# Rescheduling of GpSimd hand-over work between stages, of the first expert-routing preparation, and of the expert residual and statistics steps

A Trainium2 kernel in raw Bass, reviewed for correctness before it was run.

## The reference

~~~python
import numpy as np
import jax
import jax.numpy as jnp
def _softmax(x, axis=-1):
    return jax.nn.softmax(x, axis=axis)
def _gelu(x):
    return jax.nn.gelu(x, approximate=True)
def _silu(x):
    return jax.nn.silu(x)
def _sigmoid(x):
    return jax.nn.sigmoid(x)
def _layernorm(x, axis=-1, eps=1e-05):
    m = jnp.mean(x, axis=axis, keepdims=True)
    v = jnp.var(x, axis=axis, keepdims=True)
    return (x - m) / jnp.sqrt(v + eps)
def _scatter_add(tgt, idx, src, axis=0):
    return tgt.at[idx].add(src)
def _segment_sum(src, seg, n):
    return jax.ops.segment_sum(src, seg, n)
kernel_name = 'mk_flamingo_gated_d2_seqx_r8_eeee47'
def setup_inputs(seed: int=0):
    np.random.seed(seed)
    _w = jnp.asarray
    def _rec_inputs():
        import jax
        import jax.numpy as jnp
        _rk = jax.random.key(seed)
        x = -0.000125 + 0.9999 * jax.random.normal(jax.random.fold_in(_rk, 1), (16, 128, 128), jnp.float32)
        _lenS = 128 - jax.random.randint(jax.random.fold_in(_rk, 7), (16,), 0, max(1, 128 // 4) + 1, jnp.int32)
        _lenS2 = 77 - jax.random.randint(jax.random.fold_in(_rk, 8), (16,), 0, max(1, 77 // 4) + 1, jnp.int32)
        _ctx_768P = jax.random.normal(jax.random.fold_in(_rk, 11), (16, 16, 96), jnp.float32)
        _ctx_768c = jax.random.dirichlet(jax.random.fold_in(_rk, 511), 0.3 * jnp.ones((16,), jnp.float32), (16, 77))
        _ctx_768t = jnp.einsum('bsk,bkd->bsd', _ctx_768c, _ctx_768P)
        _ctx_768t = _ctx_768t * jax.lax.rsqrt(jnp.mean(jnp.square(_ctx_768t)) + 1e-12) * 0.953939
        ctx_768 = 0.00272024 + 0.999456 * (_ctx_768t + 0.3 * jax.random.normal(jax.random.fold_in(_rk, 611), (16, 77, 96), jnp.float32))
        _validS = jnp.arange(128)[None, :] < _lenS[:, None]
        _validS2 = jnp.arange(77)[None, :] < _lenS2[:, None]
        _causal = jnp.tril(jnp.ones((128, 128), dtype=bool))
        mask_BxS_bk0 = jnp.logical_not(jnp.broadcast_to(_validS[:, :], (16, 128)))
        _g = jax.random.normal(jax.random.fold_in(_rk, 9001), (2, 2), jnp.float32)
        _g = jnp.sign(_g) * jnp.maximum(jnp.abs(_g), 1.0) + (_g == 0) * 1.0
        g_xattn = _g[0]
        g_ffn = _g[1]
        return (x, ctx_768, mask_BxS_bk0, g_xattn, g_ffn)
    x, ctx_768, mask_BxS_bk0, g_xattn, g_ffn = _rec_inputs()
    def _L0_xattn_setup():
        import jax, jax.numpy as jnp
        import numpy as np
        N_HEADS = 16
        DIM_EMBED = 128
        DIM_CROSS = 96
        DIM_HEAD = DIM_EMBED // N_HEADS
        key = jax.random.key(seed)
        ks = jax.random.split(key, 10)
        B, Sq, Sk = (8, 512, 77)
        s_e = 1.0 / np.sqrt(DIM_EMBED)
        s_c = 1.0 / np.sqrt(DIM_CROSS)
        return {'x': jax.random.normal(ks[0], (B, Sq, DIM_EMBED), jnp.float32), 'y': jax.random.normal(ks[1], (B, Sk, DIM_CROSS), jnp.float32), 'wq': jax.random.normal(ks[2], (DIM_EMBED, DIM_EMBED), jnp.float32) * s_e, 'bq': jax.random.normal(ks[3], (DIM_EMBED,), jnp.float32) * 0.01, 'wk': jax.random.normal(ks[4], (DIM_CROSS, DIM_EMBED), jnp.float32) * s_c, 'bk': jax.random.normal(ks[5], (DIM_EMBED,), jnp.float32) * 0.01, 'wv': jax.random.normal(ks[6], (DIM_CROSS, DIM_EMBED), jnp.float32) * s_c, 'bv': jax.random.normal(ks[7], (DIM_EMBED,), jnp.float32) * 0.01, 'wo': jax.random.normal(ks[8], (DIM_EMBED, DIM_EMBED), jnp.float32) * s_e, 'bo': jax.random.normal(ks[9], (DIM_EMBED,), jnp.float32) * 0.01}
    _L0_xattn_all = _L0_xattn_setup()
    _L0_xattn_in = {k: v for k, v in _L0_xattn_all.items() if k in ('wq', 'bq', 'wk', 'bk', 'wv', 'bv', 'wo', 'bo')}
    del _L0_xattn_all
    def _L0_ffn_setup():
        import jax, jax.numpy as jnp
        import numpy as np
        HIDDEN = 128
        INTER = 256
        NUM_EXPERTS = 8
        TOPK = 2
        STD = 0.02
        key = jax.random.key(seed)
        k1, k2, k3, k4 = jax.random.split(key, 4)
        return {'hidden_states': jax.random.normal(k1, (1, 256, HIDDEN), dtype=jnp.float32), 'w1': jax.random.normal(k2, (NUM_EXPERTS, 2 * INTER, HIDDEN), dtype=jnp.float32) * STD, 'w2': jax.random.normal(k3, (NUM_EXPERTS, HIDDEN, INTER), dtype=jnp.float32) * STD, 'router_w': jax.random.normal(k4, (NUM_EXPERTS, HIDDEN), dtype=jnp.float32) * STD}
    _L0_ffn_all = _L0_ffn_setup()
    _L0_ffn_in = {k: v for k, v in _L0_ffn_all.items() if k in ('w1', 'w2', 'router_w')}
    del _L0_ffn_all
    def _L1_xattn_setup():
        import jax, jax.numpy as jnp
        import numpy as np
        NUM_HEADS = 16
        key = jax.random.key(seed)
        k1, k2, k3, k4, k5 = jax.random.split(key, 5)
        B, N, C = (4, 256, 128)
        N2, Cy = (128, 96)
        x = jax.random.normal(k1, (B, N, C), dtype=jnp.float32)
        y = jax.random.normal(k2, (B, N2, Cy), dtype=jnp.float32)
        pad_mask = jax.random.randint(k3, (B, N), 0, 2).astype(jnp.bool_)
        Wq = jax.random.normal(k4, (C, C), dtype=jnp.float32) * C ** (-0.5)
        Wkv = jax.random.normal(k5, (2 * C, Cy), dtype=jnp.float32) * Cy ** (-0.5)
        return {'x': x, 'y': y, 'pad_mask': pad_mask, 'Wq': Wq, 'Wkv': Wkv}
    _L1_xattn_all = _L1_xattn_setup()
    _L1_xattn_in = {k: v for k, v in _L1_xattn_all.items() if k in ('Wq', 'Wkv')}
    del _L1_xattn_all
    def _L1_ffn_setup():
        import jax, jax.numpy as jnp
        import numpy as np
        DIM = 128
        def _reference_tuple_inner(x, W_r, W_k, W_v, mu_r, mu_k):
            B, T, C = x.shape
            x_prev = jnp.concatenate([jnp.zeros((B, 1, C), x.dtype), x[:, :-1, :]], axis=1)
            xr = mu_r * x + (1.0 - mu_r) * x_prev
            xk = mu_k * x + (1.0 - mu_k) * x_prev
            r = jax.nn.sigmoid(jnp.einsum('btc,dc->btd', xr, W_r))
            k = jnp.einsum('btc,dc->btd', xk, W_k)
            k_act = jnp.square(jax.nn.relu(k))
            out = r * jnp.einsum('btc,dc->btd', k_act, W_v)
            new_state = x[:, -1, :]
            return (out, new_state)
        key = jax.random.key(seed)
        ks = jax.random.split(key, 6)
        B, T, C = (8, 256, DIM)
        x = jax.random.normal(ks[0], (B, T, C), dtype=jnp.float32)
        s = 1.0 / np.sqrt(C)
        W_r = jax.random.uniform(ks[1], (C, C), jnp.float32, -s, s)
        W_k = jax.random.uniform(ks[2], (C, C), jnp.float32, -s, s)
        W_v = jax.random.uniform(ks[3], (C, C), jnp.float32, -s, s)
        mu_r = jax.random.uniform(ks[4], (C,), jnp.float32)
        mu_k = jax.random.uniform(ks[5], (C,), jnp.float32)
        return {'x': x, 'W_r': W_r, 'W_k': W_k, 'W_v': W_v, 'mu_r': mu_r, 'mu_k': mu_k}
    _L1_ffn_all = _L1_ffn_setup()
    _L1_ffn_in = {k: v for k, v in _L1_ffn_all.items() if k in ('W_r', 'W_k', 'W_v', 'mu_r', 'mu_k')}
    del _L1_ffn_all
    return {'x': x, 'ctx_768': ctx_768, 'mask_BxS_bk0': mask_BxS_bk0, 'g_xattn': g_xattn, 'g_ffn': g_ffn, 'L0_xattn_wq': _L0_xattn_in['wq'], 'L0_xattn_bq': _L0_xattn_in['bq'], 'L0_xattn_wk': _L0_xattn_in['wk'], 'L0_xattn_bk': _L0_xattn_in['bk'], 'L0_xattn_wv': _L0_xattn_in['wv'], 'L0_xattn_bv': _L0_xattn_in['bv'], 'L0_xattn_wo': _L0_xattn_in['wo'], 'L0_xattn_bo': _L0_xattn_in['bo'], 'L0_ffn_w1': _L0_ffn_in['w1'], 'L0_ffn_w2': _L0_ffn_in['w2'], 'L0_ffn_router_w': _L0_ffn_in['router_w'], 'L1_xattn_Wq': _L1_xattn_in['Wq'], 'L1_xattn_Wkv': _L1_xattn_in['Wkv'], 'L1_ffn_W_r': _L1_ffn_in['W_r'], 'L1_ffn_W_k': _L1_ffn_in['W_k'], 'L1_ffn_W_v': _L1_ffn_in['W_v'], 'L1_ffn_mu_r': _L1_ffn_in['mu_r'], 'L1_ffn_mu_k': _L1_ffn_in['mu_k']}
def reference(x, ctx_768, mask_BxS_bk0, g_xattn, g_ffn, L0_xattn_wq, L0_xattn_bq, L0_xattn_wk, L0_xattn_bk, L0_xattn_wv, L0_xattn_bv, L0_xattn_wo, L0_xattn_bo, L0_ffn_w1, L0_ffn_w2, L0_ffn_router_w, L1_xattn_Wq, L1_xattn_Wkv, L1_ffn_W_r, L1_ffn_W_k, L1_ffn_W_v, L1_ffn_mu_r, L1_ffn_mu_k):
    import jax
    import jax.numpy as jnp
    def _L0_xattn_ref(x, y, wq, bq, wk, bk, wv, bv, wo, bo):
        import jax, jax.numpy as jnp
        import numpy as np
        N_HEADS = 16
        DIM_EMBED = 128
        DIM_CROSS = 96
        DIM_HEAD = DIM_EMBED // N_HEADS
        B, Sq, E = x.shape
        H, D = (N_HEADS, DIM_HEAD)
        q = (x @ wq + bq).reshape(B, Sq, H, D).transpose(0, 2, 1, 3)
        k = (y @ wk + bk).reshape(B, -1, H, D).transpose(0, 2, 1, 3)
        v = (y @ wv + bv).reshape(B, -1, H, D).transpose(0, 2, 1, 3)
        scores = jnp.einsum('bhqd,bhkd->bhqk', q, k) / jnp.sqrt(jnp.asarray(D, x.dtype))
        attn = jax.nn.softmax(scores, axis=-1)
        out = jnp.einsum('bhqk,bhkd->bhqd', attn, v)
        out = out.transpose(0, 2, 1, 3).reshape(B, Sq, E)
        return out @ wo + bo
    def _L0_ffn_ref(hidden_states, w1, w2, router_w):
        import jax, jax.numpy as jnp
        import numpy as np
        HIDDEN = 128
        INTER = 256
        NUM_EXPERTS = 8
        TOPK = 2
        STD = 0.02
        orig_shape = hidden_states.shape
        dtype = hidden_states.dtype
        x = hidden_states.reshape(-1, orig_shape[-1])
        E = w1.shape[0]
        gating = x @ router_w.T
        probs = jax.nn.softmax(gating.astype(jnp.float32), axis=-1)
        topk_w, sel = jax.lax.top_k(probs, TOPK)
        topk_w = topk_w.astype(dtype)
        combine = (jax.nn.one_hot(sel, E, dtype=dtype) * topk_w[..., None]).sum(axis=1)
        h = jnp.einsum('td,eid->tei', x, w1)
        gate = jax.nn.silu(h[..., :INTER])
        y = h[..., INTER:] * gate
        out = jnp.einsum('tei,ehi,te->th', y, w2, combine)
        return out.reshape(orig_shape)
    def _L1_xattn_ref(x, y, pad_mask, Wq, Wkv):
        import jax, jax.numpy as jnp
        import numpy as np
        NUM_HEADS = 16
        B, N, C = x.shape
        N2 = y.shape[1]
        H = NUM_HEADS
        d = C // H
        scale = d ** (-0.5)
        q = (x @ Wq.T).reshape(B, N, H, d).transpose(0, 2, 1, 3)
        kv = (y @ Wkv.T).reshape(B, N2, 2, H, d).transpose(2, 0, 3, 1, 4)
        k, v = (kv[0], kv[1])
        attn = jnp.einsum('bhnd,bhmd->bhnm', q * scale, k)
        attn = jnp.where(pad_mask[:, None, :, None], attn, jnp.float32(-1000000000.0))
        attn = jax.nn.softmax(attn, axis=-1)
        out = jnp.einsum('bhnm,bhmd->bhnd', attn, v)
        return out.transpose(0, 2, 1, 3).reshape(B, N, C)
    def _L1_ffn_ref(x, W_r, W_k, W_v, mu_r, mu_k):
        import jax, jax.numpy as jnp
        import numpy as np
        DIM = 128
        def _reference_tuple_inner(x, W_r, W_k, W_v, mu_r, mu_k):
            B, T, C = x.shape
            x_prev = jnp.concatenate([jnp.zeros((B, 1, C), x.dtype), x[:, :-1, :]], axis=1)
            xr = mu_r * x + (1.0 - mu_r) * x_prev
            xk = mu_k * x + (1.0 - mu_k) * x_prev
            r = jax.nn.sigmoid(jnp.einsum('btc,dc->btd', xr, W_r))
            k = jnp.einsum('btc,dc->btd', xk, W_k)
            k_act = jnp.square(jax.nn.relu(k))
            out = r * jnp.einsum('btc,dc->btd', k_act, W_v)
            new_state = x[:, -1, :]
            return (out, new_state)
        return _reference_tuple_inner(x, W_r, W_k, W_v, mu_r, mu_k)[0]
    x = x + jnp.tanh(g_xattn[0]) * _L0_xattn_ref(_layernorm(x, axis=-1), ctx_768, L0_xattn_wq, L0_xattn_bq, L0_xattn_wk, L0_xattn_bk, L0_xattn_wv, L0_xattn_bv, L0_xattn_wo, L0_xattn_bo)
    x = x + jnp.tanh(g_ffn[0]) * _L0_ffn_ref(_layernorm(x, axis=-1), L0_ffn_w1, L0_ffn_w2, L0_ffn_router_w)
    x = x + jnp.tanh(g_xattn[1]) * _L1_xattn_ref(_layernorm(x, axis=-1), ctx_768, mask_BxS_bk0, L1_xattn_Wq, L1_xattn_Wkv)
    x = x + jnp.tanh(g_ffn[1]) * _L1_ffn_ref(_layernorm(x, axis=-1), L1_ffn_W_r, L1_ffn_W_k, L1_ffn_W_v, L1_ffn_mu_r, L1_ffn_mu_k)
    return x
_drawn_inputs = setup_inputs
def setup_inputs(seed=0):
    import zlib
    import numpy as np
    out = dict(_drawn_inputs(seed))
    spreads = {'g_ffn': (-1.0, 0.6)}
    factors = {'L0_xattn_bq': 8.0,
     'L0_xattn_bk': 64.0,
     'L0_xattn_bv': 8.0,
     'L0_xattn_bo': 7.837,
     'L0_ffn_w1': 8.0,
     'L0_ffn_w2': 8.0,
     'L0_ffn_router_w': 8.0,
     'L1_ffn_W_r': 3.77,
     'L1_ffn_mu_r': 26.313,
     'L1_ffn_mu_k': 2.727}
    for name, (base, spread) in spreads.items():
        noise = np.random.default_rng([zlib.crc32(name.encode()), seed]).standard_normal(out[name].shape)
        drawn = base * np.exp(spread * noise) if base else spread * noise
        out[name] = jnp.asarray(drawn.astype(out[name].dtype))
    for name, factor in factors.items():
        out[name] = (out[name] * factor).astype(out[name].dtype)
    return out
~~~

## The kernel before

This version passed the check below.

Parts that the change does not touch are left out, as marked.

~~~python
from contextlib import ExitStack
from types import SimpleNamespace
import concourse.bass as bass
from concourse import mybir
F32 = mybir.dt.float32
F32R = mybir.dt.float32r
U8 = mybir.dt.uint8
ALU = mybir.AluOpType
ACT = mybir.ActivationFunctionType
AX = mybir.AxisListType
P = 128
KM = 64
KR = 16
LN_EPS = 1e-5
def flamingo_kernel(nc, x, ctx_768, mask_BxS_bk0, g_xattn, g_ffn, wq0, bq0, wk0, bk0, wv0, bv0, wo0, bo0,
                    w1, w2, router_w, wq1, wkv1, w_r, w_k, w_v, mu_r, mu_k, out):
    B, S, D = x.shape
    _, S2, DC = ctx_768.shape
    E, I2, _ = w1.shape
    I = I2 // 2
    H = 16
    DH = D // H
    SCALE = float(DH) ** -0.5
    NR = S2 - KM
    MAIN, REST = H * KM, H * KR
    COLS = MAIN + REST
    CH = COLS // P
    RG = P // 32
    HG = H // RG
    CM = MAIN // P
    NQ = B // 4
    assert S == P and D == P and H * DH == P and 0 < NR <= KR and B % 4 == 0 and E == 8 and I == 2 * P
    with ExitStack() as ctx:
        def sb(name, shape, dt=F32, stack=ctx):
            return stack.enter_context(nc.sbuf_tensor(name, shape, dt))
        def sem(name, stack=ctx):
            return stack.enter_context(nc.semaphore(name))
        bank = [ctx.enter_context(nc.psum_tensor(f"bank{i}", [P, 512], F32)) for i in range(4)]
        scores_ps = ctx.enter_context(nc.psum_tensor("scores_ps", [P, 4 * 512], F32))
        def pbank(i):
            return bank[i][:, :] if i < 4 else scores_ps[:, (i - 4) * 512:(i - 3) * 512]
        xs = sb("xs", [P, B, D])
        mean = sb("mean", [P, B])
# ... lines 44 to 93 left out
        STATS_STEPS = 7
# ... lines 95 to 114 left out
        def attention(layer, experts_rstd=None):
            def s_(name):
                return sem(f"{name}{layer}")
            xn_ready = s_("xn_ready")
            bias_added = s_("bias_added")
# ... lines 120 to 155 left out
            GROUPS = [(bank[2], 0, range(0, CM, 2)), (bank[3], 0, range(1, CM, 2)), (bank[0], 2 * P, range(CM, CH))]
            def t_after(t, n):
                return not isinstance(t, int) or t >= n
            sc = scores_ps[:].rearrange("p (g c) -> p g c", g=RG)[:, :, 0:HG * S2].rearrange(
                "p g (h k) -> p g h k", h=HG)
            def pr_main(u):
                return pr[:, u, 0:MAIN].rearrange("p (g h k) -> p g h k", g=RG, h=HG)
            def pr_rest(u):
                return pr[:, u, MAIN:COLS].rearrange("p (g h k) -> p g h k", g=RG, h=HG)[:, :, :, 0:NR]
            def parts(u):
                return pr_rest(u), pr_main(u)[:, 0:RG // 2], pr_main(u)[:, RG // 2:RG]
            def score_parts():
                return sc[:, :, :, KM:S2], sc[:, 0:RG // 2, :, 0:KM], sc[:, RG // 2:RG, :, 0:KM]
            def max_parts(u):
                m = mx[:, u, :].rearrange("p (g h) -> p g h", g=RG)
                return m, m[:, 0:RG // 2], m[:, RG // 2:RG]
            def slots(eng, body, after):
                for t in range(4):
                    body(t // 2, t % 2, t)
                with eng.Fori(2, B // 2 - 1) as g:
                    for u in range(2):
                        body(g, u, 2 * g + u)
                for t in range(B - 2, B + 3):
                    body(t // 2, t % 2, t)
                    after(t)
            def stage(t, k):
                return not isinstance(t, int) or k <= t < B + k
            def build_keys(pool, g, u):
                pool.tensor_tensor(
                    kbd[:, u, :].rearrange("p (h k) -> p h k", h=H),
                    tile_kT[:, g, u, :].unsqueeze(1).to_broadcast([P, H, S2]),
                    head_mask[:].unsqueeze(2).to_broadcast([P, H, S2]), ALU.mult).then_inc(kbd_ready, 1)
            def build_values(pool, g, u):
                v = tile_vc[:, g, u, :, layer, :]
                pool.tensor_tensor(
                    vbd[:, u, 0:CM * 32].rearrange("p (j a w) -> p j a w", j=RG, w=2 * DH)[:, :, 0:4:3, :],
                    v[:, 0, :].rearrange("p (j a w) -> p j a w", j=RG, w=2 * DH),
                    main_mask[:].unsqueeze(1).unsqueeze(1).to_broadcast([P, RG, 2, 2 * DH]), ALU.mult
                ).then_inc(vbd_ready, 1)
                pool.tensor_tensor(
                    vbd[:, u, CM * 32:(CM + RG) * 32].rearrange("p (c h d) -> p c h d", c=2, h=8),
                    v[:, 1, :].rearrange("p (c h d) -> p c h d", c=2, h=8),
                    rest_mask[:].unsqueeze(1).unsqueeze(3).to_broadcast([P, 2, 8, DH]), ALU.mult
                ).then_inc(vbd_ready, 1)
            def build_first(pool):
                for u in range(2):
                    build_keys(pool, 0, u)
                    build_values(pool, 0, u)
            def gpsimd(pool, meanwhile):
                def body(g, u, t):
                    if stage(t, 3):
                        xt = tile_xs[:, g - 2 + u, 1 - u, :]
                        pool.wait_ge(out_read, t - 2)
                        if layer == 0:
                            pool.wait_ge(bias_added, t - 2)
                        pool.tensor_tensor(xt, xt, tmp[:, 1 - u, :], ALU.add).then_inc(res_done, 1)
                    if stage(t, 0):
                        if layer == 0:
                            pool.wait_ge(xn_ready, t + 1)
                            pool.tensor_tensor(tile_xs[:, g, u, :], tile_xs[:, g, u, :], bias_bc[:],
                                               ALU.add).then_inc(bias_added, 1)
                        if stage(t, 2):
                            pool.wait_ge(pv_done, t - 1)
                            build_values(pool, g, u)
                    if stage(t, 1) and stage(t, -1):
                        pool.wait_ge(scored, 2 * t)
                        build_keys(pool, g + u, 1 - u)
                def after(t):
                    if t == B - 2:
                        pool.wait_ge(stats_step, STATS_STEPS)
                        rstd_tiles(pool, rstd_ready, 0, 4)
                    if t == B:
                        for lo in range(4, B - 4, 4):
                            rstd_tiles(pool, rstd_ready, lo, lo + 4)
                slots(pool, body, after)
                meanwhile()
                pool.wait_ge(stats_step, 2 * STATS_STEPS)
                rstd_tiles(pool, rstd_ready, B - 4, B)
            def tensor(pe, before, scores_free, after):
                def transpose_chunks(u, n):
                    ps, c0, chunks = GROUPS[n]
                    for i, c in enumerate(chunks):
                        mm = pe.transpose(ps[:, c0 + P * i:c0 + P * i + P], pr[:, u, P * c:P * c + P], ident[:])
                    mm.then_inc(pT_done, 1)
                def body(g, u, t):
                    if stage(t, 0):
                        pe.wait_ge(xn_ready, t + 1)
                        if stage(t, 3):
                            pe.wait_ge(pT_ready, 3 * (t - 2))
                            if layer == 0:
                                pe.wait_ge(rT_ready, t - 2)
                        if stage(t, 1) and layer == 1:
                            pe.wait_ge(q_ready, t)
                        pe.transpose(xn_ps, xn[:, u, :], ident[:]).then_inc(xnT_done, 1)
                    if stage(t, 2):
                        pe.wait_ge(exp_done, 3 * (t - 1))
                        if stage(t, 3):
                            pe.wait_ge(pT_ready, 3 * (t - 2))
                        transpose_chunks(u, 0)
                    if stage(t, 0):
                        pe.wait_ge(xnT_ready, t + 1)
# ... lines 257 to 304 left out
            def scalar(act, before, after):
# ... lines 306 to 346 left out
                slots(act, body, after)
            def normalise(dve, g, u, t):
                factor = tile_rstd if layer == 0 else tile_rstd_valid
                if layer == 1 and isinstance(t, int) and t == 3:
                    dve.wait_ge(experts_rstd, NQ)
                dve.tensor_scalar(xn[:, u, :], tile_xs[:, g, u, :], tile_mean[:, g, u:u + 1],
                                  factor[:, g, u:u + 1], ALU.subtract, ALU.mult).then_inc(xn_ready, 1)
            def vector(dve, after):
                def max_half(t, v, half):
                    dve.wait_ge(scored, 2 * (t - 1) + half + 1)
# ... lines 357 to 363 left out
                def body(g, u, t):
# ... lines 365 to 397 left out
                    if stage(t, -1) and stage(t, 0):
                        if stage(t, 1):
                            dve.wait_ge(xnT_done, t)
                        normalise(dve, g + u, v, t + 1)
                    if stage(t, 1):
                        dve.wait_ge(exp_done, 3 * (t - 1) + 1)
                        dve.tensor_reduce(smr[:, v, :].rearrange("p (g h) -> p g h", g=RG), pr_rest(v), AX.X,
                                          ALU.add).then_inc(part_sum, 1)
                    if stage(t, 2) and layer == 0:
                        dve.wait_ge(pv_done, t - 1)
                        dve.wait_ge(rT_ready, t - 1)
                        dve.tensor_tensor(oT[:, u, :], o_ps, rT[:, u, :], ALU.mult).then_inc(oT_ready, 1)
                    if stage(t, 3):
                        statistics(g, u, t)
                    if stage(t, 1):
                        dve.wait_ge(exp_done, 3 * t)
                        dve.tensor_reduce(smm[:, v, :].rearrange("p (g h) -> p g h", g=RG), pr_main(v), AX.X,
                                          ALU.add).then_inc(part_sum, 1)
                def after_vector(t):
                    if t == B - 2:
                        dve.wait_ge(stats, B - 4)
                        join_tiles(dve, stats_step, 0, 0, B - 4)
                    after(t)
                slots(dve, body, after_vector)
                dve.wait_ge(stats, B)
                join_tiles(dve, stats_step, STATS_STEPS, B - 4, B)
            return SimpleNamespace(build_first=build_first, normalise=normalise, gpsimd=gpsimd, tensor=tensor, scalar=scalar, vector=vector,
                                   xnT_done=xnT_done, q_done=q_done, q_ready=q_ready, scored=scored, shifted=shifted,
                                   pT_ready=pT_ready, rT_ready=rT_ready, pv_done=pv_done, vbd_ready=vbd_ready, oT_ready=oT_ready,
                                   out_read=out_read, res_done=res_done, rstd_ready=rstd_ready)
        experts_rstd = sem("experts_rstd")
        att0, att1 = attention(0), attention(1, experts_rstd)
        with ExitStack() as su:
            yrep = sb("yrep", [DC, B, 2, P], stack=su)
            w1_sb = sb("w1_sb", [P, E, 4, P], stack=su)
            wk01 = sb("wk01", [DC, 2, D], stack=su)
            wv01 = sb("wv01", [DC, 2, D], stack=su)
            w2_sb = sb("w2_sb", [P, E, I], stack=su)
            wq1_sb = sb("wq1_sb", [P, D], stack=su)
            wkv_sb = sb("wkv_sb", [P, 2, DC], stack=su)
            ffn_sb = sb("ffn_sb", [P, 3, D], stack=su)
            router_sb = sb("router_sb", [E, D], stack=su)
            wo_sb = sb("wo_sb", [P, D], stack=su)
            bk_col = sb("bk_col", [P, 1], stack=su)
            bv_col = sb("bv_col", [P, 1], stack=su)
            bo_row = sb("bo_row", [1, D], stack=su)
            bo_tg = sb("bo_tg", [1, D], stack=su)
            ones_row = sb("ones_row", [1, P], stack=su)
            g_sb = sb("g_sb", [P, 4], stack=su)
            mask_u8 = sb("mask_u8", [B, P], U8, stack=su)
            yT = pr[0:DC, 0, 0:B * S2].rearrange("p (b k) -> p b k", b=B)
            mask_f = tmp[0:B, 0, :]
# ... lines 450 to 481 left out
            SMALL = 19
            YG = [range(0, 6), range(6, 12), range(12, B)]
            with nc.Block() as block:
                @block.sync
                def _(sp):
# ... lines 487 to 503 left out
                    for pair in range(E // 2):
# ... lines 505 to 507 left out
                        sp.dma_start(w2_sb[:, es], w2[es].rearrange("e h i -> h e i")).then_inc(w_loaded[pair], 16)
                @block.gpsimd
                def _(pool):
                    pool.memset(ident[:], 0.0).then_inc(zeroed, 1)
# ... lines 512 to 530 left out
                        n += 1
                        pool.wait_ge(masks_step, n)
                        pool.affine_select(out=mask[:], in_=mask[:], compare_op=ALU.is_ge, fill=0.0, base=step - 1,
                                           pattern=[[-s, c] for s, c in pat], channel_multiplier=-1
                                           ).then_inc(masks_step, 1)
                        n += 1
                    pool.affine_select(out=tri[:], in_=tri[:], compare_op=ALU.is_gt, fill=0.0, base=0,
                                       pattern=[[1, E], [-1, E]], channel_multiplier=0)
                    for base in (0, -E):
                        pool.affine_select(out=sel_f, in_=sel_f, compare_op=ALU.not_equal, fill=1.0, base=base,
                                           pattern=[[-1, E], [0, P]], channel_multiplier=1).then_inc(masks_step, 1)
                        n += 1
                        pool.wait_ge(masks_step, n)
                    pool.tensor_copy(sel[:], sel_f)
                    pool.memset(combT[:].bitcast(F32), 0.0)
                    pool.memset(vbd[:], 0.0).then_inc(vbd_zeroed, 1)
                    pool.wait_ge(yrep_ready, 2)
                    pool.wait_ge(k_done, 6)
                    pool.memset(pr[:], 0.0)
                    pool.wait_ge(stats_step, STATS_STEPS)
                    rstd_tiles(pool, setup_rstd, 0, B)
                    pool.wait_ge(k_copied, 6)
                    pool.wait_ge(v_copied_act, 1)
                    pool.wait_ge(v_copied_dve, 1)
                    pool.wait_ge(vbd_zeroed, 1)
                    att0.build_first(pool)
                @block.tensor
                def _(pe):
                    pe.wait_ge(ident_ready, 1)
                    pe.wait_ge(y_loaded, 16)
                    for n, group in enumerate(YG):
                        for i, b in enumerate(group):
                            mm = pe.transpose(pbank(n)[0:DC, i * S2:(i + 1) * S2], y_sb[:, b, :], ident[0:S2, 0:S2])
                        mm.then_inc(yT_done, 1)
                    pe.wait_ge(small_loaded, 16 * SMALL)
                    pe.wait_ge(mask_float, 1)
                    pe.transpose(pbank(3)[:, 0:128], wq1_sb[:], ident[:])
                    for i in range(2):
                        pe.transpose(pbank(3)[0:DC, 128 + 128 * i:256 + 128 * i], wkv_sb[:, i, :], ident[:])
                    pe.transpose(pbank(3)[:, 384:384 + B], mask_f, ident[0:B, 0:B])
                    pe.transpose(pbank(3)[:, 400:400 + E], router_sb[:], ident[0:E, 0:E]).then_inc(small_T, 1)
                    for i in range(3):
                        mm = pe.transpose(pbank(4)[:, 128 * i:128 * i + 128], ffn_sb[:, i, :], ident[:])
                    mm.then_inc(small_T, 1)
                    pe.wait_ge(yT_copied, 3)
                    pe.wait_ge(small_copied, 2)
                    n = 0
                    for layer in range(2):
                        for group in YG:
                            if n >= 3:
                                pe.wait_ge(k_copied, n - 2)
# ... lines 582 to 612 left out
                def _(act):
# ... lines 614 to 643 left out
                    for n in range(3 * E // 2):
                        pair, g = n // 3, n % 3
                        act.wait_ge(wT_done, n + 1)
                        act.copy(w1h[:, 2 * pair + g, :] if g < 2 else
                                 w2h[:, 2 * pair:2 * pair + 2].rearrange("p e k d -> p (e k d)"),
                                 pbank(3 + n % 2)).then_inc(wT_high, 1)
                @block.vector
                def _(dve):
                    dve.wait_ge(small_loaded, 16 * SMALL)
# ... lines 653 to 683 left out
        UNITS = 2 * E
        LAG = 3
        HEAD = 6
# ... lines 687 to 706 left out
        def experts():
            xn_ready = sem("m_xn_ready")
            xT_done = sem("m_xT_done")
            xT_high = sem("m_xT_high")
            xT_low = sem("m_xT_low")
            lgT_done = sem("m_lgT_done")
            lgT_ready = sem("m_lgT_ready")
            routed = sem("m_routed")
            route_step = sem("m_route_step")
            exp_ready = sem("m_exp_ready")
            comb_ready = sem("m_comb_ready")
            combT_done = sem("m_combT_done")
            combT_ready = sem("m_combT_ready")
            h_done = sem("m_h_done")
            silu_done = sem("m_silu_done")
            up_done = sem("m_up_done")
            weight_spread = sem("m_weight_spread")
            y_done = sem("m_y_done")
            y_high = sem("m_y_high")
            y_low = sem("m_y_low")
            down_done = sem("m_down_done")
            oT_ready = sem("m_oT_ready")
            o_done = sem("m_o_done")
            res_done = sem("m_res_done")
            stats = sem("m_stats")
            stats_step = sem("m_stats_step")
            powered = sem("m_powered")
            STEPS = 13
            PIECES = [range(0, 1), range(1, 5), range(5, 8), range(8, 11)]
            cb_ps, row_ps, mo_ps, col_ps = pbank(4), pbank(5), pbank(6), pbank(7)
            q_xs = xs[:].rearrange("p (q i) d -> p q i d", i=4)
            q_mean = mean[:].rearrange("p (q i) -> p q i", i=4)
            q_veps = veps[:].rearrange("p (q i) -> p q i", i=4)
            q_st = st[:].rearrange("p s (q i) -> p q s i", i=4)
            q_valid = valid[:].rearrange("p (q i) -> p q i", i=4)
            q_rstd_valid = rstd_valid[:].rearrange("p (q i) -> p q i", i=4)
            q_rstd = rstd[:].rearrange("p (q i) -> p q i", i=4)
            q_bns = bns[:].rearrange("p (q i) a s -> p q i a s", i=4)
            def gate_ps(j):
                return pbank(2 * (j % 2))
            def up_ps(j):
                return pbank(2 * (j % 2) + 1)
            def program(eng, unit, prepare, finish, meanwhile=lambda: None):
                for j in range(HEAD):
                    unit(0, j, j)
                with eng.Fori(0, NQ - 1) as q:
                    for j in range(HEAD, UNITS):
                        unit(q, j, q * UNITS + j)
                        prepare(q + 1, j - HEAD)
                    for j in range(HEAD):
                        unit(q + 1, j, q * UNITS + UNITS + j)
                        if j == 0:
                            prepare(q + 1, 10)
                        finish(q, j)
                for j in range(HEAD, UNITS):
                    unit(NQ - 1, j, (NQ - 1) * UNITS + j)
                meanwhile()
                for j in range(HEAD):
                    finish(NQ - 1, j)
            def prepare_first(prepare, t):
                if t >= B - 1:
                    for piece in PIECES[t - B + 1]:
                        prepare(0, piece)
            def tensor(pe):
                def inner(q, j, n):
                    e, half = j // 2, j % 2
                    if not (isinstance(n, int) and n < 2):
                        pe.wait_ge(up_done, n - 1)
                    if j == 0:
                        pe.wait_ge(xT_low, q + 1)
                    for ps, off in ((gate_ps(j), half * P), (up_ps(j), I + half * P)):
                        wh, wl = w1h[:, e, off:off + P], w1l[:, e, off:off + P]
                        pe.matmul(ps, wl, xTh[:, q, :], start=True, stop=False)
                        pe.matmul(ps, wh, xTl[:, q, :], start=False, stop=False)
                        mm = pe.matmul(ps, wh, xTh[:, q, :], start=False, stop=True)
                    mm.then_inc(h_done, 1)
                def spread(q, j, n):
                    if not (isinstance(n, int) and n < 2):
# ... lines 785 to 798 left out
                def unit(q, j, n):
# ... lines 800 to 804 left out
                    if j % 2 == 0:
                        spread(q, j, n)
                def prepare(g, piece):
                    if piece == 1:
                        if isinstance(g, int):
                            pe.wait_ge(att0.shifted, 3 * B)
                        pe.wait_ge(xn_ready, 4 * g + 4)
                        if not isinstance(g, int):
# ... lines 813 to 843 left out
                def run():
                    pe.wait_ge(att0.pT_ready, 3 * B)
                    pe.wait_ge(att0.rT_ready, B)
                    pe.wait_ge(att0.oT_ready, B)
                    pe.wait_ge(att0.out_read, B)
                    program(pe, unit, prepare, finish)
                return lambda t: prepare_first(prepare, t), run
            def scalar(act):
                def high(j, n):
# ... lines 853 to 856 left out
                def unit(q, j, n):
                    act.wait_ge(h_done, n + 1)
                    act.activation(sg[:, j % 2, :], gate_ps(j), ACT.Silu).then_inc(silu_done, 1)
                    if not (isinstance(n, int) and n == 0):
                        high((j - 1) % UNITS, n - 1)
                def prepare(g, piece):
                    if piece == 1:
                        act.wait_ge(xT_done, g + 1)
# ... lines 865 to 880 left out
                def run():
                    load_functions(act, ACT.Silu)
                    act.wait_ge(att0.pv_done, B)
                    program(act, unit, prepare, finish)
                return lambda t: prepare_first(prepare, t), run
            def gpsimd(pool):
                def unit(q, j, n):
                    pool.wait_ge(y_high, n + 1)
                    pool.tensor_tensor(yl[:, j % 4, :], yv[:, j % 2, :], yh[:, j % 4, :].bitcast(F32),
                                       ALU.subtract).then_inc(y_low, 1)
                def prepare(g, piece):
                    pass
                def finish(q, j):
                    if j == 5:
# ... lines 895 to 898 left out
                        pool.tensor_tensor(q_rstd_valid[:, q, :], q_rstd[:, q, :], q_valid[:, q, :], ALU.mult
                                           ).then_inc(experts_rstd, 1)
                program(pool, unit, prepare, finish)
            def vector(dve):
                def unit(q, j, n):
# ... lines 904 to 910 left out
                    dve.tensor_tensor(yv[:, u, :], au[:, u, :], cb_ps, ALU.mult).then_inc(y_done, 1)
                def prepare(g, piece):
                    def step(k, ins):
                        ins.then_inc(route_step, 1)
# ... lines 915 to 917 left out
                    if piece == 0:
                        if isinstance(g, int):
                            dve.wait_ge(att0.q_done, B)
                        dve.wait_ge(att0.rstd_ready, g + 1)
                        for i in range(4):
                            dve.tensor_scalar(xm[:, i, :], q_xs[:, g, i, :], q_mean[:, g, i:i + 1],
# ... lines 924 to 929 left out
                        dve.wait_ge(routed, g + 1)
                        step(1, dve.tensor_copy(lg[:], col_ps.rearrange("p (i e) -> p i e", i=4)[:, :, 0:E]))
                        step(2, dve.tensor_reduce(lm[:], lg[:], AX.X, ALU.max))
                        step(3, dve.tensor_tensor(ex[:], lg[:], lm[:].unsqueeze(2).to_broadcast([P, 4, E]),
                                                  ALU.subtract))
                    if piece == 6:
                        dve.tensor_tensor(gt[:], other, mine, ALU.is_gt)
                        step(4, dve.tensor_tensor(ge[:], other, mine, ALU.is_equal))
                        step(5, dve.tensor_tensor(ge[:], ge[:], tri[:].unsqueeze(1).to_broadcast([P, 4, E, E]),
                                                  ALU.mult))
                    if piece == 7:
                        step(6, dve.tensor_tensor(gt[:], gt[:], ge[:], ALU.add))
                        step(7, dve.tensor_reduce(rank[:], gt[:], AX.X, ALU.add))
                        step(8, dve.tensor_scalar(rank[:], rank[:], 2.0, tg[:, 2:3], ALU.is_lt, ALU.mult))
                        dve.wait_ge(exp_ready, g + 1)
                        step(9, dve.tensor_reduce(es[:], ex[:], AX.X, ALU.add))
                    if piece == 8:
                        step(10, dve.reciprocal(er[:], es[:]))
                        step(11, dve.tensor_tensor(comb[:], ex[:], er[:].unsqueeze(2).to_broadcast([P, 4, E]),
                                                   ALU.mult))
                        step(12, dve.tensor_tensor(comb[:], comb[:], rank[:], ALU.mult))
                        step(13, dve.tensor_copy(comb2[:, :, 0:E].bitcast(F32R), comb[:]))
                        dve.tensor_tensor(comb2[:, :, E:2 * E], comb[:], comb2[:, :, 0:E], ALU.subtract
                                          ).then_inc(comb_ready, 1)
                def finish(q, j):
                    if j == 4:
                        dve.wait_ge(o_done, q + 1)
                        dve.tensor_tensor(q_xs[:, q], q_xs[:, q], col_ps.rearrange("p (i d) -> p i d", i=4),
                                          ALU.add).then_inc(res_done, 1)
                        dve.wait_ge(res_done, q + 1)
                        dve.wait_ge(silu_done, UNITS)
                        for i in range(4):
                            dve.bn_stats(q_bns[:, q, i].rearrange("p a s -> p (a s)"), q_xs[:, q, i, :]).then_inc(stats, 1)
                        dve.wait_ge(stats, 4 * q + 4)
                        join_stats(dve, stats_step, STATS_STEPS * q, q_bns[:, q], q_mean[:, q, :], q_st[:, q],
                                   q_veps[:, q, :])
                return (lambda t: prepare_first(prepare, t),
                        lambda meanwhile: program(dve, unit, prepare, finish, meanwhile))
            return SimpleNamespace(tensor=tensor, scalar=scalar, gpsimd=gpsimd, vector=vector, xT_done=xT_done,
                                   up_done=up_done, y_done=y_done, combT_ready=combT_ready, oT_ready=oT_ready,
                                   o_done=o_done, res_done=res_done)
        def channel_mixing():
            room = vc[:].rearrange("p b a l d -> p (b a l d)").rearrange("p (n u t) -> p n u t", u=2, t=512)
            xn_f = au[:].rearrange("p u (i d) -> p u i d", i=4)
            xk, xr, rs, kr, kk, ov = (room[:, i] for i in range(6))
            prev_k, prev_r = (room[:, i].rearrange("p u (i t) -> p u i t", i=4) for i in (6, 7))
            cleared = sem("f_cleared")
            xn_ready = sem("f_xn_ready")
            xT_done = sem("f_xT_done")
            prev_ready = sem("f_prev_ready")
            mix_ready = sem("f_mix_ready")
            k_done = sem("f_k_done")
            r_done = sem("f_r_done")
            relu_ready = sem("f_relu_ready")
            sigmoid_ready = sem("f_sigmoid_ready")
            kk_ready = sem("f_kk_ready")
            v_done = sem("f_v_done")
            ov_ready = sem("f_ov_ready")
            o_done = sem("f_o_done")
            res_done = sem("f_res_done")
            xT_ps, k_ps, r_ps = (lambda n: pbank(n % 2)), (lambda n: pbank(2 + n % 2)), (lambda n: pbank(4 + n % 2))
            v_ps, o_ps = pbank(6), pbank(7)
            def gpsimd(pool):
                pool.memset(prev_k[:, :, :, 0:1], 0.0).then_inc(cleared, 1)
                pool.memset(prev_r[:, :, :, 0:1], 0.0).then_inc(cleared, 1)
            def vector(dve):
                def normalise(n):
                    if n >= 2:
                        dve.wait_ge(xT_done, n - 1)
                    dve.wait_ge(att1.rstd_ready, n + 1)
                    for i in range(4):
                        b = 4 * n + i
# ... lines 1002 to 1030 left out
                def first(t):
                    if t == B + 1:
                        normalise(0)
                def run():
                    dve.wait_ge(att1.vbd_ready, 2 * B)
                    for n in range(NQ + 1):
                        if n < NQ:
                            mix(n)
                        if n + 1 < NQ:
                            normalise(n + 1)
                        if n >= 1:
                            gate(n - 1)
                        if n < NQ:
                            square(n)
                        if n >= 1:
                            residual(n - 1)
                return first, run
            def tensor(pe):
                def transpose_in(n):
                    pe.wait_ge(xn_ready, 4 * n + 4)
# ... lines 1051 to 1070 left out
                def transpose_out(n):
# ... lines 1072 to 1076 left out
                    mm.then_inc(o_done, 1)
                pe.wait_ge(att1.pT_ready, 3 * B)
                pe.wait_ge(att1.oT_ready, B)
                pe.wait_ge(att1.out_read, B)
                pe.wait_ge(att1.shifted, 3 * B)
                transpose_in(0)
                for n in range(NQ + 1):
# ... lines 1084 to 1101 left out
                before(0)
                for n in range(NQ):
                    u = n % 2
                    act.wait_ge(k_done, n + 1)
                    if n >= 2:
                        act.wait_ge(kk_ready, n - 1)
                    act.activation(kr[:, u, :], k_ps(n), ACT.Relu).then_inc(relu_ready, 1)
                    if n + 1 < NQ:
                        before(n + 1)
                    act.wait_ge(r_done, n + 1)
                    if n >= 2:
                        act.wait_ge(ov_ready, n - 1)
                    act.activation(rs[:, u, :], r_ps(n), ACT.Sigmoid).then_inc(sigmoid_ready, 1)
            def sync(sp):
                for n in range(NQ):
                    sp.wait_ge(res_done, n + 1)
                    sp.dma_start(out_dram[:, 4 * n:4 * n + 4, :], xs[:, 4 * n:4 * n + 4, :]).then_inc(out_stored, 16)
                sp.wait_ge(out_stored, 16 * NQ)
            return SimpleNamespace(gpsimd=gpsimd, tensor=tensor, scalar=scalar, vector=vector, sync=sync)
        moe, mixing = experts(), channel_mixing()
        def at_once(*_):
            pass
        with nc.Block() as block:
            @block.gpsimd
            def _(pool):
                def build_next():
                    pool.wait_ge(att0.scored, 2 * B)
                    pool.wait_ge(att0.pv_done, B)
                    att1.build_first(pool)
                att0.gpsimd(pool, build_next)
                moe.gpsimd(pool)
                att1.gpsimd(pool, at_once)
                mixing.gpsimd(pool)
            @block.tensor
            def _(pe):
                def banks_read(pe):
                    pe.wait_ge(moe.up_done, 2 * E * NQ)
                def score_banks_read():
                    pe.wait_ge(moe.y_done, 2 * E * NQ)
                    pe.wait_ge(moe.combT_ready, NQ)
                    pe.wait_ge(moe.oT_ready, NQ)
                    pe.wait_ge(moe.res_done, NQ)
                prepare_first, run = moe.tensor(pe)
                att0.tensor(pe, at_once, at_once, prepare_first)
                run()
                att1.tensor(pe, banks_read, score_banks_read, at_once)
                mixing.tensor(pe)
            @block.scalar
            def _(act):
                def buffers_free(act):
                    load_functions(act, ACT.Exp)
                    act.wait_ge(moe.o_done, NQ)
                    act.wait_ge(moe.up_done, 2 * E * NQ)
                prepare_first, run = moe.scalar(act)
                att0.scalar(act, at_once, prepare_first)
                run()
                att1.scalar(act, buffers_free, at_once)
                mixing.scalar(act)
            @block.vector
            def _(dve):
                def normalise_next():
                    dve.wait_ge(moe.xT_done, NQ)
                    dve.wait_ge(experts_rstd, 1)
                    att1.normalise(dve, 0, 0, 0)
                prepare_first, run = moe.vector(dve)
                att0.normalise(dve, 0, 0, 0)
                att0.vector(dve, prepare_first)
                run(normalise_next)
                first, mix_all = mixing.vector(dve)
                att1.vector(dve, first)
                mix_all()
            @block.sync
            def _(sp):
                mixing.sync(sp)
_INS = ['x', 'ctx_768', 'mask_BxS_bk0', 'g_xattn', 'g_ffn', 'L0_xattn_wq', 'L0_xattn_bq', 'L0_xattn_wk',
        'L0_xattn_bk', 'L0_xattn_wv', 'L0_xattn_bv', 'L0_xattn_wo', 'L0_xattn_bo', 'L0_ffn_w1', 'L0_ffn_w2',
        'L0_ffn_router_w', 'L1_xattn_Wq', 'L1_xattn_Wkv', 'L1_ffn_W_r', 'L1_ffn_W_k', 'L1_ffn_W_v', 'L1_ffn_mu_r',
        'L1_ffn_mu_k']
def kernel(**inputs):
# ... lines 1181 to 1186 left out
    for name in _INS:
        a = _np.ascontiguousarray(inputs[name])
        arrays[f"in_{name}_dram"] = a
        args.append(nc.dram_tensor(f"in_{name}_dram", a.shape, _mybir.dt.from_np(a.dtype), kind="ExternalInput").ap())
    shape = inputs["x"].shape
    out = nc.dram_tensor("out_dram", shape, _mybir.dt.float32, kind="ExternalOutput").ap()
    flamingo_kernel(nc, *args, out)
    r = _run(nc, [arrays], core_ids=[0])
    return r.results[0]["out_dram"]
~~~

## The change

The change shortens the seams between the stages of the fused kernel. The first block-diagonal keys of the second attention are built as soon as the first attention's scores are finished, with the values following after its last product. The channel-mixing border memsets move inside the second attention's tail. Routing for the first expert group is packed into earlier tail slots and its unused last piece is dropped. The expert residual, the statistics and their join are spread over three units instead of one.

~~~diff
--- before.py
+++ after.py
@@ -196,13 +196,15 @@
                     vbd[:, u, CM * 32:(CM + RG) * 32].rearrange("p (c h d) -> p c h d", c=2, h=8),
                     v[:, 1, :].rearrange("p (c h d) -> p c h d", c=2, h=8),
                     rest_mask[:].unsqueeze(1).unsqueeze(3).to_broadcast([P, 2, 8, DH]), ALU.mult
                 ).then_inc(vbd_ready, 1)
-            def build_first(pool):
+            def build_first_keys(pool):
                 for u in range(2):
                     build_keys(pool, 0, u)
+            def build_first_values(pool):
+                for u in range(2):
                     build_values(pool, 0, u)
-            def gpsimd(pool, meanwhile):
+            def gpsimd(pool, meanwhile, at_end):
                 def body(g, u, t):
                     if stage(t, 3):
                         xt = tile_xs[:, g - 2 + u, 1 - u, :]
                         pool.wait_ge(out_read, t - 2)
@@ -226,10 +228,11 @@
                         rstd_tiles(pool, rstd_ready, 0, 4)
                     if t == B:
                         for lo in range(4, B - 4, 4):
                             rstd_tiles(pool, rstd_ready, lo, lo + 4)
+                        meanwhile()
                 slots(pool, body, after)
-                meanwhile()
+                at_end()
                 pool.wait_ge(stats_step, 2 * STATS_STEPS)
                 rstd_tiles(pool, rstd_ready, B - 4, B)
             def tensor(pe, before, scores_free, after):
                 def transpose_chunks(u, n):
@@ -420,9 +423,10 @@
                     after(t)
                 slots(dve, body, after_vector)
                 dve.wait_ge(stats, B)
                 join_tiles(dve, stats_step, STATS_STEPS, B - 4, B)
-            return SimpleNamespace(build_first=build_first, normalise=normalise, gpsimd=gpsimd, tensor=tensor, scalar=scalar, vector=vector,
+            return SimpleNamespace(build_first_keys=build_first_keys, build_first_values=build_first_values,
+                                   normalise=normalise, gpsimd=gpsimd, tensor=tensor, scalar=scalar, vector=vector,
                                    xnT_done=xnT_done, q_done=q_done, q_ready=q_ready, scored=scored, shifted=shifted,
                                    pT_ready=pT_ready, rT_ready=rT_ready, pv_done=pv_done, vbd_ready=vbd_ready, oT_ready=oT_ready,
                                    out_read=out_read, res_done=res_done, rstd_ready=rstd_ready)
         experts_rstd = sem("experts_rstd")
@@ -552,9 +556,10 @@
                     pool.wait_ge(k_copied, 6)
                     pool.wait_ge(v_copied_act, 1)
                     pool.wait_ge(v_copied_dve, 1)
                     pool.wait_ge(vbd_zeroed, 1)
-                    att0.build_first(pool)
+                    att0.build_first_keys(pool)
+                    att0.build_first_values(pool)
                 @block.tensor
                 def _(pe):
                     pe.wait_ge(ident_ready, 1)
                     pe.wait_ge(y_loaded, 16)
@@ -731,9 +736,9 @@
             stats = sem("m_stats")
             stats_step = sem("m_stats_step")
             powered = sem("m_powered")
             STEPS = 13
-            PIECES = [range(0, 1), range(1, 5), range(5, 8), range(8, 11)]
+            PIECES = [range(0, 1), range(1, 8), range(8, 10), range(0)]
             cb_ps, row_ps, mo_ps, col_ps = pbank(4), pbank(5), pbank(6), pbank(7)
             q_xs = xs[:].rearrange("p (q i) d -> p q i d", i=4)
             q_mean = mean[:].rearrange("p (q i) -> p q i", i=4)
             q_veps = veps[:].rearrange("p (q i) -> p q i", i=4)
@@ -754,10 +759,8 @@
                         unit(q, j, q * UNITS + j)
                         prepare(q + 1, j - HEAD)
                     for j in range(HEAD):
                         unit(q + 1, j, q * UNITS + UNITS + j)
-                        if j == 0:
-                            prepare(q + 1, 10)
                         finish(q, j)
                 for j in range(HEAD, UNITS):
                     unit(NQ - 1, j, (NQ - 1) * UNITS + j)
                 meanwhile()
@@ -951,16 +954,18 @@
                         step(13, dve.tensor_copy(comb2[:, :, 0:E].bitcast(F32R), comb[:]))
                         dve.tensor_tensor(comb2[:, :, E:2 * E], comb[:], comb2[:, :, 0:E], ALU.subtract
                                           ).then_inc(comb_ready, 1)
                 def finish(q, j):
-                    if j == 4:
+                    if j == 3:
                         dve.wait_ge(o_done, q + 1)
                         dve.tensor_tensor(q_xs[:, q], q_xs[:, q], col_ps.rearrange("p (i d) -> p i d", i=4),
                                           ALU.add).then_inc(res_done, 1)
+                    if j == 4:
                         dve.wait_ge(res_done, q + 1)
                         dve.wait_ge(silu_done, UNITS)
                         for i in range(4):
                             dve.bn_stats(q_bns[:, q, i].rearrange("p a s -> p (a s)"), q_xs[:, q, i, :]).then_inc(stats, 1)
+                    if j == 5:
                         dve.wait_ge(stats, 4 * q + 4)
                         join_stats(dve, stats_step, STATS_STEPS * q, q_bns[:, q], q_mean[:, q, :], q_st[:, q],
                                    q_veps[:, q, :])
                 return (lambda t: prepare_first(prepare, t),
@@ -1123,16 +1128,17 @@
             pass
         with nc.Block() as block:
             @block.gpsimd
             def _(pool):
-                def build_next():
+                def keys_next():
                     pool.wait_ge(att0.scored, 2 * B)
+                    att1.build_first_keys(pool)
+                def values_next():
                     pool.wait_ge(att0.pv_done, B)
-                    att1.build_first(pool)
-                att0.gpsimd(pool, build_next)
+                    att1.build_first_values(pool)
+                att0.gpsimd(pool, keys_next, values_next)
                 moe.gpsimd(pool)
-                att1.gpsimd(pool, at_once)
-                mixing.gpsimd(pool)
+                att1.gpsimd(pool, lambda: mixing.gpsimd(pool), at_once)
             @block.tensor
             def _(pe):
                 def banks_read(pe):
                     pe.wait_ge(moe.up_done, 2 * E * NQ)
~~~

## The check

The check is the build for the chip, then a run in the instruction-level simulator with its race detector on. The run must end, and the outputs must be finite and agree with the reference within bounds. The ways it can end:

A. it passes
B. a data race: two accesses to the same memory (SBUF, PSUM or DRAM) that nothing orders, a PSUM bank conflict among them
C. a semaphore race: a wait that different increments can meet, or an increment or clear that is not ordered with a wait and can change what the wait sees
D. deadlock or hang: instructions wait on each other for ever, whether the build finds the cycle, the simulator stops, or the run times out
E. NaN or inf turns up in an output or on the way
F. wrong values: finite, but they differ from the reference by more than the check allows
G. a read of memory that was never written or still holds another tile's data, or an access out of bounds
H. the build refuses the kernel: no space, an operand or instruction that the hardware rules do not allow, or a check of the builder such as low-precision accumulation
I. the chip stops the program with an error

## The review, before the run

**Keys for the next attention (`kbd`).** `keys_next` now runs on Pool after slot t = B of the first attention.
- The last `build_keys` of that attention is at t = B-2, for tile B-1, because of `stage(t, 1) and stage(t, -1)`.
- `pool.wait_ge(att0.scored, 2 * B)` waits for all 32 score halves, so TensorE has finished reading both `kbd` slots.
- Pool still owes the residuals of tiles B-2 and B-1. By then `res_done` is B-2, and the lagged waits on `tmp` should need less. Scoring of tile B-1 does not need Pool's slot B+1. No cycle found.

**Values (`vbd`).** `values_next` keeps `pool.wait_ge(att0.pv_done, B)` after the slots, as before. In the setup only the order of keys and values changes. Each call still gives two `kbd_ready` and four `vbd_ready` increments.

**Border memsets (`vc`).** This is the place that deserves the least trust.
- `room` is a view of `vc` with 8192 floats per partition. `prev_r` is `room[:, 7]`, which is batches 14 and 15, and the memset writes d = 0 of each `(a, l)`.
- `build_values` for tile 15 of layer 1 reads those elements in Pool slot 15. The memset follows in slot 16.
- Formerly Pool had passed `out_read` = 16 first, which implies `vbd_ready` had been consumed. Now the last such wait is `pool.wait_ge(out_read, t - 2)` = 14, which covers tile 13 only.
- What remains is a write after a read on one in-order queue. Both instructions use the same partitions, so each Q7 core sees its own reads before its own writes. The GPSIMD page of the Trainium skill warns of a later instruction reading what a different core wrote, which this is not.
- The code's own waits (`bias_added`, `masks_step`, `vbd_zeroed`) cover read-after-write and write-after-write. A detector that also demands a semaphore for write-after-read on one engine would object.
- - VectorE's writes to `room` still wait on `att1.vbd_ready` = 2B, and `cleared` still receives two increments.

**First routing preparation.** Pieces 1 to 7 now run after slot B, and 8 to 9 after slot B+1.
- Each engine keeps the same piece order.
- TensorE, ScalarE and VectorE already met after slot B in pieces 1 to 4, so longer runs there add no backward dependence on slot B+1.
- The PSUM used is banks 5 and 7, guarded by `pe.wait_ge(att0.shifted, 3 * B)`. The attention tail should use only banks 0 to 3.
- The routing buffers are declared in lines not shown. If one aliases an attention buffer, the earlier slot could race.

**Piece 10.** The call and its place in `PIECES` are both removed. VectorE's visible pieces end at 8 and Pool's `prepare` is empty. TensorE cannot be using 10 for the combine transpose if `spread` needs it in unit 0. ScalarE could have copied `combT` there; that would hang on `combT_ready`. The consistent removal suggests the piece was empty.

**Expert `finish` on VectorE.** The wait on `o_done` moves to j = 3.
- TensorE may run ahead: `inner` for unit 4 needs `up_done` through unit 2, and for unit 5 through unit 3. VectorE has finished unit 3. Even if the output transposes sit after unit 4, they can complete.
- `res_done` is incremented at j = 3 and waited for at j = 4. The four `stats` increments per group precede `4 * q + 4` at j = 5.
- Pool's `finish` at j = 5 waits for statistics that VectorE produces after its own unit 5, which needs nothing later from Pool.
- On the final group the three steps run back to back in the same order.

**Values and shapes.** No arithmetic, dtype, layout or access pattern changes. No new memory is read, and no operand form is new for the build.

The remaining risks are the unsemaphored same-queue overwrite of `vc`, hidden aliasing, and a hidden use of piece 10.

Chances: A 0.60, B 0.22, C 0.02, D 0.09, E 0.01, F 0.03, G 0.01, H 0.01, I 0.01.

Forecast: A.

## The result

The version failed with a data race.

~~~text
RaceCondition: Single-core race (core 0)
WRITE(vc) without proper synchronization with prior op READ(vc) which is Pool instruction #249, but this WRITE is only synchronized with Pool instructions through #248.
Prior Instruction I-902 :  PL TensorTensor wait:S[pv_done1]>=14 out=[dt.float32@vbd_set+384:[[768, 128], [64, 4], [48, 2], [1, 16]]] in=[dt.float32@vc_set+7808:[[8192, 128], [1, 128]], dt.float32@main_mask_set:[[16, 128], [0, 4], [0, 2], [1, 16]]] op=AluOpType.mult  update:S[vbd_ready1]++1
Current Instruction I-909 :  PL Memset out=[dt.float32@vc_set+7168:[[8192, 128], [128, 8]]] mode=Const constant=0  update:S[f_cleared]++1
~~~

## The repair

A later version passed the same check. Against the failing version:

~~~diff
--- before.py
+++ after.py
@@ -989,18 +989,19 @@
             sigmoid_ready = sem("f_sigmoid_ready")
             kk_ready = sem("f_kk_ready")
             v_done = sem("f_v_done")
             ov_ready = sem("f_ov_ready")
             o_done = sem("f_o_done")
             res_done = sem("f_res_done")
             xT_ps, k_ps, r_ps = (lambda n: pbank(n % 2)), (lambda n: pbank(2 + n % 2)), (lambda n: pbank(4 + n % 2))
             v_ps, o_ps = pbank(6), pbank(7)
             def gpsimd(pool):
+                pool.wait_ge(att1.vbd_ready, 2 * B)
                 pool.memset(prev_k[:, :, :, 0:1], 0.0).then_inc(cleared, 1)
                 pool.memset(prev_r[:, :, :, 0:1], 0.0).then_inc(cleared, 1)
             def vector(dve):
                 def normalise(n):
                     if n >= 2:
                         dve.wait_ge(xT_done, n - 1)
                     dve.wait_ge(att1.rstd_ready, n + 1)
                     for i in range(4):
                         b = 4 * n + i
~~~

## Why

**The fault.** The change turns `att1.gpsimd(pool, at_once)` followed by `mixing.gpsimd(pool)` into `att1.gpsimd(pool, lambda: mixing.gpsimd(pool), at_once)`. It also moves `meanwhile()` into the `if t == B:` branch. The two memsets of channel mixing therefore run after Pool slot 16 of the second attention instead of after slot 18.

**The write.** `room` views `vc` as eight pieces of 1024 floats per partition. `prev_r` is piece 7, so it starts at 7 × 1024 = 7168. Its memset touches column 0 of each 128-float row, eight elements in all. That is I-909, with `vc_set+7168` and `[128, 8]`.

**The read.** A batch takes 8192 / 16 = 512 floats of `vc`. The main half of layer 1 for tile 15 starts at 15 × 512 + 128 = 7808. That is I-902, and its `wait:S[pv_done1]>=14` fits `pool.wait_ge(pv_done, t - 1)` at t = 15. The memset's sixth element is 7168 + 5 × 128 = 7808, the first element of that read. Its eighth, 8064, falls in the second multiply of the same `build_values`, whose read also starts at 8064.

**The missing order.** Pool issues the multiply in slot 15 and the memset after slot 16. The last `out_read` wait before the memset is `pool.wait_ge(out_read, t - 2)` = 14, which covers tiles 0 to 13. Nothing Pool waits for afterwards implies that the multiplies of tile 15 have completed. The tool says this: the read is Pool instruction #249, and the write is ordered only through #248.

In the old place Pool had passed `out_read` = 16 at slot 18. That version passed the check. The memset of `prev_k` covers batches 12 and 13, which `out_read` = 14 does reach, and the tool did not name it.

**The repair.** The one added line is `pool.wait_ge(att1.vbd_ready, 2 * B)` before the memsets.
- Each `build_values` increments `vbd_ready` twice. Two tiles from `build_first_values` give 4 and slots 2 to 15 give 28, so the total is 32 = 2B.
- The value 32 is reached only when both multiplies of tile 15 have completed.
- The increments come from instructions already ahead in Pool's own queue, so the wait needs no later work and cannot deadlock.

The line adds a real completion order between the readers and the writer, so it cures the fault and does not merely hide it from the checker. It also keeps the early position of the memsets.

**Unrelated lines.** The repair leaves everything else as it was, and that version passed. The split of keys and values, `keys_next` and `values_next`, the new `PIECES`, the removal of piece 10 and the spread of `finish` over j = 3, 4 and 5 therefore play no part.

**Not settled.** The lines shown do not say by which chain the memset became ordered through #248. The run stopped at the first report, so whether the second multiply would have been reported too is not run.

## On a chip

Probably only the checker objects. The GPSIMD Engine Reference page of the Trainium skill says core k serves the same 16 partitions of every instruction and starts the next one once its own share is done; multiply and memset both span all 128 partitions, so each core would finish its reads before its own memset. No chip run is shown, so this rests on that page and the operand patterns alone.

## The review in hindsight

The review named the cause exactly and then chose another letter. It singled out the memsets on `vc` as the least trusted place. It placed the read in slot 15 and the write in slot 16, and it computed `out_read` = 14 against the former 16.

The step that went wrong comes after "What remains is a write after a read on one in-order queue." From there it argued about the Q7 cores, which answers whether a chip would misbehave. The check asks whether something orders the two accesses. It even wrote that "A detector that also demands a semaphore for write-after-read on one engine would object", yet gave B only 0.22.

What was assumed without support is that program order on Pool counts as order for a write after a read. The code gave reason to doubt it. Pool waits on its own semaphores `bias_added`, `masks_step` and `vbd_zeroed`, so the kernel does not treat the Pool queue as order for the dependences those waits cover. The review saw those waits and sorted them by kind of hazard, but showed no line that exempts a write after a read. Its own finding that the move dropped the covering wait should have weighed more.

The suspicions about piece 10 and hidden aliasing came to nothing: the repaired version keeps those lines and passed.

## What to carry to other kernels

When work moves earlier on an engine, list the waits that engine had passed at the old place and no longer has at the new one, then ask which earlier accesses each of them covered. Include accesses by the same engine: the race detector here demanded a completed semaphore between a Pool read and a later Pool overwrite of the same bytes. Here a wait on the reader's own completion count, taken to its last increment, restored the order and kept the early position; check in each case that no other access to the same bytes is left uncovered. Judge the check and the chip separately, since order that may be enough for one was not enough for the other.
